# A change to a kernel

A Trainium2 kernel in Tile for eight cores. Each change is traced through the code before it is run; then its result is given, and at the end why.

## The inputs

From the reference program:

~~~python
kernel_name = 'mk_seq_postln_d1_jaxref_r4_8566f2'
~~~

The reference program's inputs, by name, type and shape, before any split over the cores:

~~~text
L0_attn_q: bfloat16 [4, 2048, 256]
L0_attn_in_proj_weight: bfloat16 [768, 256]
L0_attn_in_proj_bias: bfloat16 [768]
L0_attn_out_w: bfloat16 [256, 256]
L0_attn_out_b: bfloat16 [256]
L0_attn_rel_pe: bfloat16 [129, 16]
L0_ffn_Wr: bfloat16 [8, 256]
L0_ffn_Wqkv: bfloat16 [8, 256, 384]
L0_ffn_Wo: bfloat16 [8, 128, 256]
~~~

## The kernel

This version passes the check below. Parts that the changes do not touch are left out, as marked.

~~~python
import numpy as np
import ml_dtypes
import concourse.bass as bass
import concourse.tile as tile
from concourse import mybir
from concourse.kernels.custom_comms.mesh import (
    tile_mesh_allgather_device,
    tile_mesh_alltoall_device,
)
F32 = mybir.dt.float32
F16 = mybir.dt.float16
BF = mybir.dt.bfloat16
ACTF = mybir.ActivationFunctionType
OP = mybir.AluOpType
AX = mybir.AxisListType
GROUPS = [list(range(8))]
NB = 4
L = 2048
E = 256
PITCH = 384
DELAY = 5
def input_shard_spec():
    w = ("core_a", "core_b", "hbm")
    return {"L0_ffn_Wqkv": (w, None, None), "L0_ffn_Wo": (w, None, None)}
def _dump(name, ap):
    pass
def _host_constants():
    bf = ml_dtypes.bfloat16
    c = {}
    c["identb"] = np.eye(128, dtype=np.float32).astype(bf)
    c["nidentb"] = (-np.eye(128, dtype=np.float32)).astype(bf)
    c["identf"] = np.eye(128, dtype=np.float32)
    c["ident64"] = np.concatenate([np.eye(64)] * 2, 0).astype(np.float16)
    c["trib"] = np.triu(np.ones((128, 128), np.float32), 1).astype(bf)
    place = np.zeros((32, 2, 128), np.float32)
    psel = np.zeros((128, 64), np.float16)
    dmask = np.zeros((32, 2), np.float32)
    col = np.zeros((128, 2), np.float32)
    for r in range(32):
        for t in range(2):
# ... lines 41 to 51 left out
    c["iota256"] = np.tile(np.arange(256, dtype=np.float32), (128, 1)).astype(bf)
# ... lines 53 to 55 left out
    c["rope"] = np.concatenate([np.cos(ang), np.sin(ang)], -1).astype(np.float32).astype(bf)
    i = np.arange(128)
    c["causal"] = np.where(i[:, None] >= i[None], 0.0, -1e30).astype(np.float32)
    c["eye8"] = np.eye(8, dtype=np.float32)
    c["iota15"] = np.tile(np.arange(1, 16, dtype=np.float32), (128, 1))
    return c
PACKS = {
    "a32": (F32, ("identf", "cols", "place", "dmask")),
    "a16": (BF, ("identb", "nidentb", "psel", "ident64")),
    "b32": (F32, ("causal", "iota15")),
    "b16": (BF, ("trib", "iota256", "rope")),
}
class K:
    def __init__(self, tc, ins, out):
        self.tc, self.nc, self.ins, self.out = tc, tc.nc, ins, out
        self.cready = set()
    def setup(self):
        tc, nc, ins = self.tc, self.nc, self.ins
        cp = self.cp
        cc = _host_constants()
        self.pid = nc.sync.partition_id()
        pid = self.pid
        self.const = {}
        def load(pack, eng):
# ... lines 80 to 89 left out
            t = cp.tile(list(whole.shape), dt, name="c_" + pack)
# ... lines 91 to 95 left out
        self.xt0 = self.load_x(0)
        load("a16", nc.scalar)
        load("a32", nc.scalar)
        con = self.const
        self.identb, self.nidentb = con["identb"], con["nidentb"]
        self.psel, self.ident64 = con["psel"].bitcast(F16), con["ident64"].bitcast(F16)
        self.identf, self.cols = con["identf"], con["cols"]
        self.pgen = self.preps()
        for _ in range(5):
            next(self.pgen)
        place = con["place"][0:32, :].rearrange("p (a c) -> p a c", a=2)
        dmask = con["dmask"][0:32, :]
        wrow = self.sp.tile([32, 3, E], BF, name="wrow")
        ip = ins["L0_attn_in_proj_weight"].rearrange("(s r) e -> r s e", s=3)
        nc.sync.dma_start(out=wrow[:], in_=ip[bass.ds(pid * 32, 32), :, :])
        rel = self.sp.tile([128, 16], BF, name="rel")
        nc.scalar.dma_start(out=rel[:], in_=ins["L0_attn_rel_pe"][1:129, :])
        r0b = self.sp.tile([128, 16], BF, name="r0b")
        nc.scalar.dma_start(out=r0b[:], in_=ins["L0_attn_rel_pe"][0:1, :].broadcast_to([128, 16]))
        brow = self.sp.tile([32, 3], BF, name="brow")
# ... lines 116 to 118 left out
        brow2 = self.sp.tile([1, 3, 32], BF, name="brow2")
# ... lines 120 to 122 left out
        ones1 = self.sp.tile([1, 128], F32, name="ones1")
        nc.vector.memset(ones1[:], 1.0)
        self.W = cp.tile([128, 2, 96], BF, name="W")
        pv = self.psm("pv", BF)
# ... lines 127 to 132 left out
        drep = self.sp.tile([128, 2, 64], F32, name="drep")
# ... lines 134 to 142 left out
        th = self.sp.tile([128, 128], F16, name="th")
        self.T = cp.tile([128, 128], F16, name="T")
        nc.vector.tensor_scalar(out=th[:], in0=pt[:, 0:128], scalar1=maskk, scalar2=None, op0=OP.mult)
        nc.vector.tensor_tensor(out=self.T[:], in0=pt[:, 0:128], in1=th[:], op=OP.subtract)
        delta = self.sp.tile([32, 1], F32, name="delta")
        nc.vector.tensor_copy(out=delta[:], in_=pt[0:32, 127:128])
        dm = self.sp.tile([32, 4, 32], F32, name="dm")
        nc.vector.memset(dm[:], 0.0)
        nc.vector.tensor_scalar(out=dm[:, :, 0:2], in0=dmask.unsqueeze(1).broadcast_to([32, 4, 2]), scalar1=delta[:], scalar2=None, op0=OP.mult)
        wf = self.sp.tile([32, E], F32, name="wf")
        nc.vector.tensor_copy(out=wf[:], in_=wrow[:, 0, :])
        bfl = self.sp.tile([32, 3], F32, name="bfl")
# ... lines 155 to 158 left out
        self.WC = cp.tile([128, 2, 2, 32], BF, name="WC")
# ... lines 160 to 163 left out
        r0rep = self.sp.tile([1, 2, 64], F32, name="r0rep")
# ... lines 165 to 175 left out
        bq2 = self.sp.tile([1, 2, 32], F32, name="bq2")
# ... lines 177 to 179 left out
        self.bias = cp.tile([128, 3], F32, name="bias")
        nc.vector.tensor_copy(out=self.bias[:], in_=pb[:, 0:3])
        self.bqv = cp.tile([128, 64], F32, name="bqv")
        nc.vector.tensor_copy(out=self.bqv[:], in_=pb[:, 64:128])
        self.band = nc.dram_tensor("band", [4 * L * PITCH], F16)
        self.qk = nc.dram_tensor("qk", [2 * 64 * L], F16)
        self.aux = nc.dram_tensor("aux", [128 * 1024], F16)
        self.rr = [cp.tile([128, 2, 4, 384], F16, name=f"rr{h}") for h in range(2)]
        for t in self.rr:
            nc.gpsimd.memset(t[:, :, :, 0:128], 0.0)
        self.mexp = [cp.tile([128, 16, 32], BF, name=f"mexp{i}") for i in range(2)]
        for t in self.mexp:
            nc.gpsimd.memset(t[:], 0.0)
        self.KTb = [cp.tile([128, L], F16, name=f"KT{i}") for i in range(2)]
        self.QTb = [cp.tile([128, L], F16, name=f"QT{i}") for i in range(2)]
# ... lines 195 to 198 left out
        self.VT = [cp.tile([128, 16, 2, 33], F16, name=f"VT{i}") for i in range(2)]
# ... lines 200 to 203 left out
    def setup2(self):
        nc, ins, cp, load = self.nc, self.ins, self.cp, self.load
        pid = self.pid
        load("b32", nc.sync)
        load("b16", nc.sync)
        con = self.const
        self.trib, self.iota, self.causal, self.iota15 = con["trib"], con["iota256"], con["causal"], con["iota15"]
        self.rope = con["rope"].rearrange("p (t c) -> p t c", t=16)
        e8 = nc.inline_tensor(self.cc["eye8"], name="cst_eye8")
        self.emask = cp.tile([128, 8], F32, name="emask")
        nc.sync.dma_start(out=self.emask[:], in_=e8[bass.ds(pid, 1), :].broadcast_to([128, 8]))
        self.iotap = cp.tile([128, 2], F32, name="iotap")
        nc.vector.tensor_copy(out=self.iotap[:, 0:1], in_=self.cols[:, 1:2])
        nc.vector.tensor_scalar(out=self.iotap[:, 1:2], in0=self.cols[:, 1:2], scalar1=128.0, scalar2=None, op0=OP.add)
        self.onesb = cp.tile([128, 128], BF, name="onesb")
        nc.vector.memset(self.onesb[:], 1.0)
        self.nhalf = cp.tile([128, 1], F32, name="nhalf")
        nc.vector.memset(self.nhalf[:], -0.5)
        ow = self.sp.tile([128, 2, E], BF, name="ow")
# ... lines 223 to 227 left out
        self.OW = cp.tile([128, 2, E], F16, name="OW")
        nc.vector.tensor_copy(out=self.OW[:], in_=pt[:, 0:512].rearrange("p (j c) -> p j c", j=2))
        obr = cp.tile([1, E], BF, name="obr")
        nc.sync.dma_start(out=obr[:], in_=ins["L0_attn_out_b"][:].unsqueeze(0))
        self.obr = obr
        wr = self.sp.tile([8, E], BF, name="wr")
        nc.sync.dma_start(out=wr[:], in_=ins["L0_ffn_Wr"][:, :])
        wrf = self.sp.tile([8, E], F32, name="wrf")
# ... lines 236 to 239 left out
        self.WR = cp.tile([128, 2, 8], F32, name="WR")
        nc.vector.tensor_copy(out=self.WR[:], in_=pr[:, 0:16].rearrange("p (j c) -> p j c", j=2))
        sq = self.sp.tile([128, 2, 8], F32, name="sq")
        nc.vector.tensor_tensor(out=sq[:], in0=self.WR[:], in1=self.WR[:], op=OP.mult)
        onesf = self.sp.tile([128, 128], F32, name="onesf")
# ... lines 245 to 248 left out
        n8 = self.sp.tile([128, 8], F32, name="n8")
        nc.vector.tensor_tensor(out=n8[:], in0=pn[:, 0:8], in1=self.emask[:], op=OP.mult)
        n1 = self.sp.tile([128, 1], F32, name="n1")
        nc.vector.tensor_reduce(out=n1[:], in_=n8[:], op=OP.add, axis=AX.X)
        half = self.sp.tile([128, 1], F32, name="half")
        nc.vector.memset(half[:], 0.5)
        bnd = self.sp.tile([128, 1], F32, name="bnd")
        nc.gpsimd.tensor_tensor(out=bnd[:], in0=n1[:], in1=half[:], op=OP.pow)
        self.lo0 = cp.tile([128, 1], F32, name="lo0")
# ... lines 258 to 260 left out
        for k in range(6):
            s = cp.tile([128, 1], F32, name=f"step{k}")
            nc.vector.tensor_scalar(out=s[:], in0=self.lo0[:], scalar1=-2.0 / 16 ** (k + 1), scalar2=None, op0=OP.mult)
            iw = cp.tile([128, 15], F32, name=f"iw{k}")
# ... lines 265 to 267 left out
        self.th0 = cp.tile([128, 15], F32, name="th0")
        nc.vector.tensor_scalar(out=self.th0[:], in0=self.iw[0][:], scalar1=self.lo0[:], scalar2=None, op0=OP.add)
        self.wqkv = cp.tile([128, 2, 384], BF, name="wqkv")
        nc.sync.dma_start(out=self.wqkv[:], in_=ins["L0_ffn_Wqkv"][0].rearrange("(j p) c -> p j c", p=128))
        self.wo = cp.tile([128, E], BF, name="wo")
        nc.sync.dma_start(out=self.wo[:], in_=ins["L0_ffn_Wo"][0])
    def psm(self, name, dt=F32):
        return self.pm.tile([128, 512 if dt is F32 else 1024], dt, name=name, tag="misc")
    def preps(self):
        for b in range(NB):
            yield from self.prep(b)
    def load_x(self, b):
        xt = self.ap.tile([128, 16, E], BF, name="xtok", tag="xtok", bufs=1)
        for i in range(2):
            self.nc.sync.dma_start(out=xt[:, 8 * i : 8 * i + 8, :],
                                   in_=self.ins["L0_attn_q"][b, 1024 * i : 1024 * i + 1024].rearrange("(t p) e -> p t e", p=128))
        return xt
    def prep(self, b):
# ... lines 286 to 288 left out
        xT = ap.tile([128, 2, L], BF, name="xT", tag="xT", bufs=1)
# ... lines 290 to 299 left out
        KT, QT = self.KTb[b % 2], self.QTb[b % 2]
        self.KT[b], self.QT[b] = KT, QT
        HL = ap.tile([128, 2, 1024], F16, name="HL", tag="HL", bufs=1)
        H = HL[:, 0, :]
# ... lines 304 to 321 left out
        ext = self.wp.tile([128, 2], F16, name="ext", tag="ext")
        for i, op in enumerate((OP.max, OP.min)):
            e1 = self.wp.tile([128, 512], F16, name="e1", tag="e1", bufs=1)
# ... lines 325 to 327 left out
            e2 = self.wp.tile([128, 1], F32, name="e2", tag="e2")
# ... lines 329 to 334 left out
        ex2 = self.wp.tile([128, 2, 32], F32, name="ex2", tag="ex2")
        nc.vector.tensor_copy(out=ex2[:], in_=pe[:, 0:128].rearrange("p (a t c) -> p a t c", a=2, t=2)[:, :, 1, :])
        exb = self.wp.tile([128, 2, 32], F32, name="exb", tag="exb")
# ... lines 338 to 340 left out
        VT = self.VT[b % 2]
        mexp = self.mexp[b % 2]
        for i in range(2):
# ... lines 344 to 348 left out
            qv = self.wp.tile([128, 8, 64], F32, name="qv", tag="qv", bufs=1)
# ... lines 350 to 355 left out
            g1 = self.wp.tile([128, 8, 32], F32, name="g1", tag="g1", bufs=1)
            g2 = self.wp.tile([128, 8, 32], F32, name="g2", tag="g2", bufs=1)
# ... lines 358 to 360 left out
            gm = self.wp.tile([128, 8, 2], F32, name="gm", tag="gm")
# ... lines 362 to 373 left out
        A = ap.tile([128, 2, 512], F16, name="A", tag="A", bufs=1)
# ... lines 375 to 384 left out
        for m in range(4):
            C = self.C[b][m] = ap.tile([128, 2, 8, 320], F16, name="C", tag="C", bufs=4)
            for h in range(2):
                rr = self.rr[h]
                p = self.psm("prr")
                for t in range(4):
                    tt = 4 * m + t
                    nc.tensor.matmul(p[:, 128 * t : 128 * t + 128], QT[64 * h : 64 * h + 48, 128 * tt : 128 * tt + 128], self.T[64 * h : 64 * h + 48, :],
                                     start=(t == 0), stop=True, skip_group_check=True)
                pv = p[:].rearrange("p (t c) -> p t c", t=4)
                hi, lo = (rr[:, s, :, 128:256] for s in range(2))
                if b == 0:
                    nc.vector.tensor_copy(out=hi, in_=pv)
                    nc.vector.tensor_tensor(out=lo, in0=pv, in1=hi, op=OP.subtract)
                else:
                    r32 = self.wp.tile([128, 4, 128], F32, name="r32", tag="r32")
                    nc.scalar.copy(out=r32[:], in_=pv)
                    nc.gpsimd.tensor_copy(out=hi, in_=r32[:])
                    nc.gpsimd.tensor_tensor(out=lo, in0=r32[:], in1=hi, op=OP.subtract)
                    yield
                yield
                for s in range(2):
                    nc.vector.tensor_copy(out=rr[:, s, :, 256:384], in_=rr[:, s, :, 255:256].broadcast_to([128, 4, 128]))
                base = (4 * h + m) * 1024 * PITCH
                nc.sync.dma_start(out=bass.AP(band, base + w0, [[PITCH, 128], [128 * PITCH, 8], [1, 384 - w0]]),
                                  in_=rr[:, :, :, w0:384].rearrange("p s t c -> p (s t) c"))
                self.cready.add((b, m)) if h else None
                nc.sync.dma_start(out=C[64 * h : 64 * h + 64].rearrange("p s t c -> p (s t) c"),
                                  in_=bass.AP(band, base + 63, [[PITCH - 1, 64], [64 * PITCH, 16], [1, 320]]))
                yield
    def scores(self, b, m, k):
        nc = self.nc
        KT, QT, C = self.KT[b], self.QT[b], self.C[b]
        S = self.pst.tile([128, 2, 512], F32, name="S", tag="S")
# ... lines 419 to 425 left out
        for x, (sl, rows) in enumerate(mms):
# ... lines 427 to 437 left out
        P = self.pp.tile([128, 1024], F16, name="P", tag="P")
        nc.scalar.activation(out=P[:], in_=S[:].rearrange("p h q -> p (h q)"), func=ACTF.Exp)
        return P
    def values(self, b, m, k, P, first, last):
        nc = self.nc
        VT = self.VT[b % 2]
        if first:
            self.acc = [self.pa.tile([128, 512], F32, name=f"acc{r}", tag=f"acc{r}") for r in range(2)]
        for h in range(2):
            for qb in range(4):
                for r in range(2):
                    c0 = (qb * 2 + h) * 33
                    nc.tensor.matmul(self.acc[r][:, c0 : c0 + 33], P[64 * r : 64 * r + 64, 512 * h + 128 * qb : 512 * h + 128 * qb + 128],
                                     VT[64 * r : 64 * r + 64, k, h, :], start=(first and h == 0 and qb == 0), stop=True, skip_group_check=True)
        if not last:
            return
        if m % 2 == 0:
            self.osend[b, m // 2] = self.ap.tile([128, 8, 32], F32, name="osend", tag="osend")
        osend = self.osend[b, m // 2]
        t0 = self.wp.tile([128, 264], F32, name="t0", tag="t0")
        nc.vector.tensor_copy(out=t0[:], in_=self.acc[0][:, 0:264])
        t1 = self.wp.tile([128, 4, 2, 33], F32, name="t1", tag="t1")
        nc.vector.tensor_tensor(out=t1[:].rearrange("p a b c -> p (a b c)"), in0=self.acc[1][:, 0:264], in1=t0[:], op=OP.add)
        rl = self.wp.tile([128, 4, 2, 1], F32, name="rl", tag="rl")
        nc.vector.reciprocal(out=rl[:], in_=t1[:, :, :, 32:33])
        nc.vector.tensor_tensor(out=t1[:, :, :, 0:16], in0=t1[:, :, :, 0:16], in1=t1[:, :, :, 16:32], op=OP.add)
        so = 4 * (m % 2)
        nc.vector.tensor_tensor(out=osend[:, so : so + 4, :].rearrange("p a (h d) -> p a h d", h=2), in0=t1[:, :, :, 0:16],
                                in1=rl[:].broadcast_to([128, 4, 2, 16]), op=OP.mult)
    def main(self):
        pend = []
        for b in range(NB):
            n = 0
            for m in range(4):
                bandk = [k for k in range(16) if 4 * m - 1 <= k <= 4 * m + 4]
                order = [k for k in range(16) if k not in bandk] + bandk
                for i, k in enumerate(order):
                    P = self.scores(b, m, k)
                    done = None
                    if len(pend) == 2:
                        v = pend.pop(0)
                        self.values(*v)
                        if v[-1]:
                            done = v[:2]
                    pend.append((b, m, k, P, i == 0, i == 15))
                    yield b, n, done
                    n += 1
        for v in pend:
            self.values(*v)
    def layernorm(self, y, out):
        nc, wp = self.nc, self.wp
        st = wp.tile([128, 6], F32, name="bnst", tag="bnst")
        nc.vector.bn_stats(out=st[:], in_=y)
        mv = wp.tile([128, 2], F32, name="bnmv", tag="bnmv")
        nc.vector.bn_aggr(out=mv[:], in_=st[:])
        ve = wp.tile([128, 1], F32, name="bnve", tag="bnve")
        nc.vector.tensor_scalar(out=ve[:], in0=mv[:, 1:2], scalar1=1e-5, scalar2=None, op0=OP.add)
        rs = wp.tile([128, 1], F32, name="bnrs", tag="bnrs")
        nc.gpsimd.tensor_tensor(out=rs[:], in0=ve[:], in1=self.nhalf[:], op=OP.pow)
        nc.vector.tensor_scalar(out=out, in0=y, scalar1=mv[:, 0:1], scalar2=rs[:], op0=OP.subtract, op1=OP.mult)
    def post_x(self, b, a):
        nc, tc, fp, wp = self.nc, self.tc, self.fp, self.wp
        orecv = fp.tile([128, 8, 32], F32, name="orecv", tag="orecv")
        tile_mesh_alltoall_device(tc, orecv[:], self.osend[b, a][:], replica_groups=GROUPS)
        x0 = fp.tile([128, E], BF, name="x0", tag="x0")
        src = self.ins["L0_attn_q"][b].rearrange("(r p) e -> r p e", p=128)
        nc.sync.dma_start(out=x0[:], in_=src[bass.ds(self.pid + 8 * a, 1)].rearrange("o p e -> (o p) e"))
        for _ in range(DELAY):
            yield
        p = self.psm("po")
        for j in range(2):
            nc.tensor.transpose(p[:, 128 * j : 128 * j + 128], orecv[:, 4 * j : 4 * j + 4, :].rearrange("p r c -> p (r c)"), self.identf)
        oh = wp.tile([128, 256], F16, name="oh", tag="oh")
        ol = wp.tile([128, 256], F16, name="ol", tag="ol")
        nc.vector.tensor_copy(out=oh[:], in_=p[:, 0:256])
        nc.vector.tensor_tensor(out=ol[:], in0=p[:, 0:256], in1=oh[:], op=OP.subtract)
        yield
        p = self.psm("pj")
        for i, o in enumerate((oh, ol)):
            for j in range(2):
                nc.tensor.matmul(p[:, 0:256], o[:, 128 * j : 128 * j + 128], self.OW[:, j, :], start=(i == 0 and j == 0), stop=False)
        nc.tensor.matmul(p[:, 0:256], self.onesb[0:1, :], self.obr[:], start=False, stop=True)
        y = wp.tile([128, E], F32, name="y", tag="y")
        nc.vector.tensor_tensor(out=y[:], in0=p[:, 0:256], in1=x0[:], op=OP.add)
        x = fp.tile([128, E], F32, name="xown", tag="xown", bufs=4)
        self.layernorm(y[:], x[:])
        self.xown[b, a] = x
        yield
        p = self.psm("pxt")
        for j in range(2):
            nc.tensor.transpose(p[:, 128 * j : 128 * j + 128], x[:, 128 * j : 128 * j + 128], self.identf)
        xf = wp.tile([128, 256], F32, name="xf", tag="xf")
        nc.vector.tensor_copy(out=xf[:], in_=p[:, 0:256])
        snd = fp.tile([128, 136], F32, name="xsend", tag="xsend")
        nc.vector.tensor_copy(out=snd[:, 0:128].bitcast(BF), in_=x[:])
        yield
        p = self.psm("plg")
        for j in range(2):
            nc.tensor.matmul(p[:, 0:8], xf[:, 128 * j : 128 * j + 128], self.WR[:, j, :], start=(j == 0), stop=(j == 1))
        nc.vector.tensor_copy(out=snd[:, 128:136], in_=p[:, 0:8])
        xall = fp.tile([128, 8, 136], F32, name="xall", tag="xall")
        tile_mesh_allgather_device(tc, xall[:], snd[:], "R p f -> S p R f", replica_groups=GROUPS)
        self.xall[b, a] = xall
        for _ in range(DELAY if a else 1):
            yield
    def post_f(self, b):
        nc, tc, fp, wp = self.nc, self.tc, self.fp, self.wp
        xall = [self.xall[b, a] for a in range(2)]
        last = b == NB - 1
        lg = wp.tile([128, 16, 8], F32, name="lg", tag="lg")
        for a in range(2):
            nc.vector.tensor_tensor(out=lg[:, 8 * a : 8 * a + 8, :], in0=xall[a][:, :, 128:136],
                                    in1=self.emask[:].unsqueeze(1).broadcast_to([128, 8, 8]), op=OP.mult)
        v = wp.tile([128, 16], F32, name="v", tag="v")
        nc.vector.tensor_reduce(out=v[:], in_=lg[:], op=OP.add, axis=AX.X)
        lo, th = self.lo0, self.th0
        for k in range(6):
            ge = wp.tile([128, 15, 16], F32, name="ge", tag="ge")
            nc.vector.tensor_tensor(out=ge[:], in0=v[:].unsqueeze(1).broadcast_to([128, 15, 16]), in1=th[:].unsqueeze(2).broadcast_to([128, 15, 16]), op=OP.is_ge)
            ct = wp.tile([128, 15], BF, name="ct", tag="ct")
# ... lines 558 to 563 left out
            if k < 5:
                nxt = wp.tile([128, 15], F32, name="nxt", tag="nxt")
                nc.vector.tensor_scalar(out=nxt[:], in0=self.iw[k + 1][:], scalar1=lo[:], scalar2=None, op0=OP.add)
            ok = wp.tile([128, 15], F32, name="ok", tag="ok")
            n = wp.tile([128, 1], F32, name="nok", tag="nok")
            nc.vector.tensor_scalar(out=ok[:], in0=p[:, 0:15], scalar1=256.0, scalar2=0.0, op0=OP.is_ge, op1=OP.add, accum_out=n[:])
            if k < 5:
                th = wp.tile([128, 15], F32, name="thr", tag="thr")
                nc.vector.scalar_tensor_tensor(out=th[:], in0=n[:].broadcast_to([128, 15]), scalar=self.steps[k][:], in1=nxt[:], op0=OP.mult, op1=OP.add)
            lo2 = wp.tile([128, 1], F32, name="lo", tag="lo")
            nc.vector.scalar_tensor_tensor(out=lo2[:], in0=n[:], scalar=self.steps[k][:], in1=lo[:], op0=OP.mult, op1=OP.add)
            lo = lo2
        sel = wp.tile([128, 16], BF, name="sel", tag="sel")
        nc.vector.tensor_scalar(out=sel[:], in0=v[:], scalar1=lo[:], scalar2=None, op0=OP.is_ge)
        inc = wp.tile([128, 16], F32, name="inc", tag="inc")
        nc.vector.tensor_tensor_scan(out=inc[:], data0=self.onesf16[:], data1=sel[:], initial=0.0, op0=OP.mult, op1=OP.add)
        exc = wp.tile([128, 16], BF, name="exc", tag="exc")
# ... lines 581 to 583 left out
        nc.tensor.matmul(p[:, 0:16], self.trib, sel[:], start=True, stop=False)
        nc.tensor.matmul(p[:, 0:16], self.onesb[:], exc[:], start=False, stop=True)
        sl = wp.tile([128, 16], F32, name="sl", tag="sl")
        nc.vector.scalar_tensor_tensor(out=sl[:], in0=p[:, 0:16], scalar=1.0, in1=sel[:], op0=OP.add, op1=OP.mult)
        nc.vector.tensor_scalar(out=sl[:], in0=sl[:], scalar1=-1.0, scalar2=None, op0=OP.add)
        slb = fp.tile([128, 8, 2], BF, name="slb", tag="slb")
        nc.vector.tensor_copy(out=slb[:], in_=sl[:].rearrange("p (a r) -> p r a", a=2))
        slr = fp.tile([128, 8, 2], BF, name="slr", tag="slr")
        tile_mesh_alltoall_device(tc, slr[:], slb[:], replica_groups=GROUPS)
        yield
        rg = wp.tile([128, 16, 2], BF, name="rg", tag="rg")
        nc.vector.tensor_copy(out=rg[:, :, 0], in_=v[:])
        nc.vector.tensor_tensor(out=rg[:, :, 1], in0=v[:], in1=rg[:, :, 0], op=OP.subtract)
        Sel = fp.tile([128, 16, 256], BF, name="Sel", tag="big")
        for q in range(16):
            (nc.vector if last or q % 2 else nc.gpsimd).tensor_scalar(out=Sel[:, q, :], in0=self.iota, scalar1=sl[:, q : q + 1], scalar2=None, op0=OP.is_equal)
            if q % 4 == 3 and not last:
                yield
        if not last:
            for _ in range(4):
                yield
        p = self.psm("pxg")
        for q in range(16):
            for j in range(2):
                nc.tensor.matmul(p[:, 256 * j : 256 * j + 256], xall[q // 8][:, q % 8, 64 * j : 64 * j + 64].bitcast(BF), Sel[:, q, :],
                                 start=(q == 0 and j == 0), stop=(q == 15), skip_group_check=True)
            if q % 4 == 3 and q < 15 and not last:
                yield
        XgT = fp.tile([128, 2, 256], BF, name="XgT", tag="XgT")
        nc.vector.tensor_copy(out=XgT[:], in_=p[:].rearrange("p (j c) -> p j c", j=2))
        yield
        p = self.psm("prg")
        first = True
        for s in range(2):
            for q in range(16):
                nc.tensor.matmul(p[:, 128 * s : 128 * s + 64], Sel[:, q, 128 * s : 128 * s + 128], self.rope[:, q, :], start=first, stop=True, skip_group_check=True)
                first = False
                nc.tensor.matmul(p[:, 128 * s + 64 : 128 * s + 66], Sel[:, q, 128 * s : 128 * s + 128], rg[:, q, :], start=False, stop=True, skip_group_check=True)
        cs = wp.tile([128, 2, 66], F32, name="cs", tag="cs")
        nc.vector.tensor_copy(out=cs[:], in_=p[:, 0:256].rearrange("p (s c) -> p s c", s=2)[:, :, 0:66])
        yield
        ga = wp.tile([128, 2], F32, name="ga", tag="ga")
        nc.vector.tensor_tensor(out=ga[:], in0=cs[:, :, 64], in1=cs[:, :, 65], op=OP.add)
        nc.vector.tensor_scalar(out=ga[:], in0=ga[:], scalar1=-1.0, scalar2=80.0, op0=OP.mult, op1=OP.min)
        ge2 = wp.tile([128, 2], F32, name="ge2", tag="ge2")
        nc.scalar.activation(out=ge2[:], in_=ga[:], func=ACTF.Exp)
        nc.vector.tensor_scalar(out=ge2[:], in0=ge2[:], scalar1=1.0, scalar2=None, op0=OP.add)
        QK = fp.tile([128, 2, 2, 128], BF, name="QK", tag="QK")
        V = fp.tile([128, 2, 128], BF, name="V", tag="V")
        for s in range(2):
            p = self.psm("pqkv")
            for j in range(2):
                nc.tensor.matmul(p[:, 0:384], XgT[:, j, 128 * s : 128 * s + 128], self.wqkv[:, j, :], start=(j == 0), stop=(j == 1))
            qk = p[:, 0:256].rearrange("p (x d) -> p x d", x=2)
            tc1 = wp.tile([128, 2, 2, 32], F32, name="tc1", tag="tc1")
            ts1 = wp.tile([128, 2, 2, 32], F32, name="ts1", tag="ts1")
# ... lines 640 to 649 left out
        selT = fp.tile([128, 2, 2, 8, 128], BF, name="selT", tag="big")
        for a in range(2):
# ... lines 652 to 654 left out
            for s in range(2):
                nc.vector.tensor_scalar(out=selT[:, s, a, :, :], in0=p[:].rearrange("p (e t) -> p e t", e=8),
                                        scalar1=self.iotap[:, s : s + 1], scalar2=None, op0=OP.is_equal)
            yield
        p = self.psm("pqt", BF)
        for x in range(2):
            for s in range(2):
                nc.tensor.transpose(p[:, 256 * x + 128 * s : 256 * x + 128 * s + 128], QK[:, s, x, :], self.identb)
        QKT = fp.tile([128, 2, 256], BF, name="QKT", tag="QKT")
        nc.vector.tensor_copy(out=QKT[:], in_=p[:, 0:512].rearrange("p (x c) -> p x c", x=2))
        yield
        p = self.psm("psc")
        nc.tensor.matmul(p[:, 0:128], QKT[:, 0, 0:128], QKT[:, 1, 0:128], start=True, stop=True, skip_group_check=True)
        nc.tensor.matmul(p[:, 128:384], QKT[:, 0, 128:256], QKT[:, 1, :], start=False, stop=True, skip_group_check=True)
        sm = wp.tile([128, 384], F32, name="sm", tag="sm", bufs=1)
        nc.vector.tensor_tensor(out=sm[:, 0:128], in0=p[:, 0:128], in1=self.causal, op=OP.add)
        nc.vector.tensor_copy(out=sm[:, 128:256], in_=p[:, 128:256])
        nc.vector.tensor_tensor(out=sm[:, 256:384], in0=p[:, 256:384], in1=self.causal, op=OP.add)
        mx = wp.tile([128, 2], F32, name="mx", tag="mx")
# ... lines 674 to 678 left out
        pr = wp.tile([128, 384], F32, name="pr", tag="pr", bufs=1)
        rsum = wp.tile([128, 2], F32, name="rsum", tag="rsum")
# ... lines 681 to 684 left out
        pb = wp.tile([128, 384], BF, name="pb", tag="pb")
# ... lines 686 to 691 left out
        pT = wp.tile([128, 384], BF, name="pT", tag="pT")
# ... lines 693 to 697 left out
        avT = wp.tile([128, 256], BF, name="avT", tag="avT")
        nc.vector.tensor_copy(out=avT[:], in_=p[:, 0:256])
        yield
        p = self.psm("pxp")
        for s in range(2):
            nc.tensor.matmul(p[:, 256 * s : 256 * s + 256], avT[:, 128 * s : 128 * s + 128], self.wo[:], start=(s == 0), stop=True, skip_group_check=True)
        xp = fp.tile([128, 512], BF, name="xp", tag="xp")
        nc.vector.tensor_copy(out=xp[:], in_=p[:])
        xpa = fp.tile([128, 8, 512], BF, name="xpa", tag="big")
        tile_mesh_allgather_device(tc, xpa[:], xp[:], "R p f -> S p R f", replica_groups=GROUPS)
        yield
        for _ in range(DELAY):
            yield
        for a in range(2):
            p = self.psm("pfin")
            for e in range(8):
                for s in range(2):
                    if e == 4 and s == 0 and not last:
                        yield
                    nc.tensor.matmul(p[:, 0:256], selT[:, s, a, e, :], xpa[:, e, 256 * s : 256 * s + 256], start=(e == 0 and s == 0), stop=(e == 7 and s == 1))
            y = wp.tile([128, E], F32, name="y", tag="y")
            nc.vector.tensor_tensor(out=y[:], in0=p[:, 0:256], in1=self.xown[b, a][:], op=OP.add)
            fin = fp.tile([128, E], BF, name="fin", tag="fin")
            self.layernorm(y[:], fin[:])
            fall = fp.tile([128, 8, E], BF, name="fall", tag="fall", bufs=1)
            tile_mesh_allgather_device(tc, fall[:], fin[:], "R p f -> S p R f", replica_groups=GROUPS)
            nc.sync.dma_start(out=self.out[b, 1024 * a : 1024 * a + 1024].rearrange("(r p) e -> p r e", p=128), in_=fall[:])
            yield
def _drain(*gens):
    for g in gens:
        for _ in g:
            pass
def kernel(tc, ins, outs):
    nc = tc.nc
    k = K(tc, ins, outs[0])
    PS = bass.MemoryType.PSUM
    with tc.tile_pool(name="cp", bufs=1) as k.cp, tc.tile_pool(name="ap", bufs=2) as k.ap, tc.tile_pool(
        name="wp", bufs=2
    ) as k.wp, tc.tile_pool(name="pp", bufs=5) as k.pp, tc.tile_pool(
        name="pst", bufs=2, space=PS
    ) as k.pst, tc.tile_pool(name="pa", bufs=1, space=PS) as k.pa, tc.tile_pool(name="pm", bufs=2, space=PS) as k.pm:
        k.KT, k.QT, k.C, k.osend, k.xown, k.xall = {}, {}, {}, {}, {}, {}
        with tc.tile_pool(name="sp", bufs=1) as k.sp:
# ... lines 741 to 744 left out
            k.onesf16 = k.cp.tile([128, 16], F32, name="onesf16")
            nc.vector.memset(k.onesf16[:], 1.0)
        with tc.tile_pool(name="fp", bufs=2, reuse_waits="tile") as k.fp:
            posts = []
            engines = {mybir.EngineType.PE, mybir.EngineType.Activation, mybir.EngineType.DVE}
            with tc.manual_schedule(engines=engines):
                for b, n, done in k.main():
                    if done is not None and done[1] % 2 == 1:
                        posts.append(k.post_x(done[0], done[1] // 2))
                        if done[1] == 3:
                            posts.append(k.post_f(done[0]))
                    while posts and next(posts[0], posts) is posts:
                        posts.pop(0)
                    if n % 8 in (0, 2, 3, 5, 7):
                        next(k.pgen, None)
                _drain(*posts)
                _drain(k.post_x(NB - 1, 1), k.post_f(NB - 1))
~~~

## The check

Each version is built for the chip and then run in the instruction-level simulator with its race detector on. The run must end, and the outputs must be finite and agree with the reference within bounds. A version can fail by a data race, a semaphore race, a deadlock, NaN or inf, wrong values, a read of memory that it has not written, or a refusal by the build. The simulator fills memory that was never written with NaN and refuses most reads of bytes that still belong to an earlier tile. Tile gives a tile its slot at its first write; tiles of one tag take their slots in the order in which the code first writes them, while other ready work may be reordered; a deadlock over slots is found when the kernel is built.

## Change 1, to the kernel above

~~~diff
--- before.py
+++ after.py
@@ -31,6 +31,7 @@
     c["nidentb"] = (-np.eye(128, dtype=np.float32)).astype(bf)
     c["identf"] = np.eye(128, dtype=np.float32)
     c["ident64"] = np.concatenate([np.eye(64)] * 2, 0).astype(np.float16)
+    c["identh"] = np.eye(128).astype(np.float16)
     c["trib"] = np.triu(np.ones((128, 128), np.float32), 1).astype(bf)
     place = np.zeros((32, 2, 128), np.float32)
     psel = np.zeros((128, 64), np.float16)
@@ -61,7 +62,7 @@
     return c
 PACKS = {
     "a32": (F32, ("identf", "cols", "place", "dmask")),
-    "a16": (BF, ("identb", "nidentb", "psel", "ident64")),
+    "a16": (BF, ("identb", "nidentb", "psel", "ident64", "identh")),
     "b32": (F32, ("causal", "iota15")),
     "b16": (BF, ("trib", "iota256", "rope")),
 }
@@ -99,6 +100,7 @@
         con = self.const
         self.identb, self.nidentb = con["identb"], con["nidentb"]
         self.psel, self.ident64 = con["psel"].bitcast(F16), con["ident64"].bitcast(F16)
+        self.identh = con["identh"].bitcast(F16)
         self.identf, self.cols = con["identf"], con["cols"]
         self.pgen = self.preps()
         for _ in range(5):
@@ -393,15 +395,8 @@
                                      start=(t == 0), stop=True, skip_group_check=True)
                 pv = p[:].rearrange("p (t c) -> p t c", t=4)
                 hi, lo = (rr[:, s, :, 128:256] for s in range(2))
-                if b == 0:
-                    nc.vector.tensor_copy(out=hi, in_=pv)
-                    nc.vector.tensor_tensor(out=lo, in0=pv, in1=hi, op=OP.subtract)
-                else:
-                    r32 = self.wp.tile([128, 4, 128], F32, name="r32", tag="r32")
-                    nc.scalar.copy(out=r32[:], in_=pv)
-                    nc.gpsimd.tensor_copy(out=hi, in_=r32[:])
-                    nc.gpsimd.tensor_tensor(out=lo, in0=r32[:], in1=hi, op=OP.subtract)
-                    yield
+                (nc.scalar.copy if b else nc.vector.tensor_copy)(out=hi, in_=pv)
+                nc.vector.tensor_tensor(out=lo, in0=pv, in1=hi, op=OP.subtract)
                 yield
                 for s in range(2):
                     nc.vector.tensor_copy(out=rr[:, s, :, 256:384], in_=rr[:, s, :, 255:256].broadcast_to([128, 4, 128]))
@@ -451,12 +446,14 @@
                                      VT[64 * r : 64 * r + 64, k, h, :], start=(first and h == 0 and qb == 0), stop=True, skip_group_check=True)
         if not last:
             return
-        if m % 2 == 0:
-            self.osend[b, m // 2] = self.ap.tile([128, 8, 32], F32, name="osend", tag="osend")
-        osend = self.osend[b, m // 2]
-        t0 = self.wp.tile([128, 264], F32, name="t0", tag="t0")
+        split = b == NB - 1
+        if m == 0 or (split and m == 2):
+            nh = 1 if split else 2
+            self.osend[b, m // 2] = self.ap.tile([128, 8, nh, 32], F32, name="osend", tag="osend%d" % nh, bufs=1 if nh == 2 else 2)
+        osend = self.osend[b, m // 2 if split else 0][:, :, 0 if split else m // 2, :]
+        t0 = self.wp.tile([128, 264], F32, name="t0", tag="t0", bufs=1)
         nc.vector.tensor_copy(out=t0[:], in_=self.acc[0][:, 0:264])
-        t1 = self.wp.tile([128, 4, 2, 33], F32, name="t1", tag="t1")
+        t1 = self.wp.tile([128, 4, 2, 33], F32, name="t1", tag="t1", bufs=1)
         nc.vector.tensor_tensor(out=t1[:].rearrange("p a b c -> p (a b c)"), in0=self.acc[1][:, 0:264], in1=t0[:], op=OP.add)
         rl = self.wp.tile([128, 4, 2, 1], F32, name="rl", tag="rl")
         nc.vector.reciprocal(out=rl[:], in_=t1[:, :, :, 32:33])
@@ -484,61 +481,109 @@
                     n += 1
         for v in pend:
             self.values(*v)
-    def layernorm(self, y, out):
+    def ln_stats(self, y, n):
         nc, wp = self.nc, self.wp
-        st = wp.tile([128, 6], F32, name="bnst", tag="bnst")
-        nc.vector.bn_stats(out=st[:], in_=y)
-        mv = wp.tile([128, 2], F32, name="bnmv", tag="bnmv")
-        nc.vector.bn_aggr(out=mv[:], in_=st[:])
-        ve = wp.tile([128, 1], F32, name="bnve", tag="bnve")
-        nc.vector.tensor_scalar(out=ve[:], in0=mv[:, 1:2], scalar1=1e-5, scalar2=None, op0=OP.add)
-        rs = wp.tile([128, 1], F32, name="bnrs", tag="bnrs")
-        nc.gpsimd.tensor_tensor(out=rs[:], in0=ve[:], in1=self.nhalf[:], op=OP.pow)
-        nc.vector.tensor_scalar(out=out, in0=y, scalar1=mv[:, 0:1], scalar2=rs[:], op0=OP.subtract, op1=OP.mult)
-    def post_x(self, b, a):
+        mv = wp.tile([128, n, 2], F32, name="bnmv", tag="bnmv%d" % n)
+        for i in range(n):
+            st = wp.tile([128, 6], F32, name="bnst", tag="bnst")
+            nc.vector.bn_stats(out=st[:], in_=y[:, i, :])
+            nc.vector.bn_aggr(out=mv[:, i, :], in_=st[:])
+        ve = wp.tile([128, n], F32, name="bnve", tag="bnve%d" % n)
+        nc.vector.tensor_scalar(out=ve[:], in0=mv[:, :, 1], scalar1=1e-5, scalar2=None, op0=OP.add)
+        rs = wp.tile([128, n], F32, name="bnrs", tag="bnrs%d" % n)
+        nc.gpsimd.tensor_tensor(out=rs[:], in0=ve[:], in1=self.nhalf[:].broadcast_to([128, n]), op=OP.pow)
+        return mv, rs
+    def ln_apply(self, y, n, stats, out):
+        mv, rs = stats
+        for i in range(n):
+            self.nc.vector.tensor_scalar(out=out[:, i, :], in0=y[:, i, :], scalar1=mv[:, i, 0:1], scalar2=rs[:, i : i + 1], op0=OP.subtract, op1=OP.mult)
+    def post_x(self, b, halves):
         nc, tc, fp, wp = self.nc, self.tc, self.fp, self.wp
-        orecv = fp.tile([128, 8, 32], F32, name="orecv", tag="orecv")
-        tile_mesh_alltoall_device(tc, orecv[:], self.osend[b, a][:], replica_groups=GROUPS)
-        x0 = fp.tile([128, E], BF, name="x0", tag="x0")
-        src = self.ins["L0_attn_q"][b].rearrange("(r p) e -> r p e", p=128)
-        nc.sync.dma_start(out=x0[:], in_=src[bass.ds(self.pid + 8 * a, 1)].rearrange("o p e -> (o p) e"))
+        n = len(halves)
+        tail = b == NB - 1
+        t = str(n)
+        orecv = fp.tile([128, 8, n, 32], F32, name="orecv", tag="orecv" + t, bufs=1)
+        tile_mesh_alltoall_device(tc, orecv[:].rearrange("p r a c -> p r (a c)"), self.osend[b, halves[0]][:].rearrange("p r a c -> p r (a c)"),
+                                  replica_groups=GROUPS, stream="o")
+        x0 = fp.tile([128, n, E], BF, name="x0", tag="x0" + t, bufs=1)
+        src = self.ins["L0_attn_q"][b].rearrange("(a r p) e -> r p a e", p=128, r=8)
+        nc.sync.dma_start(out=x0[:], in_=src[bass.ds(self.pid, 1), :, halves[0] : halves[0] + n, :].rearrange("o p a e -> (o p) a e"))
         for _ in range(DELAY):
             yield
-        p = self.psm("po")
-        for j in range(2):
-            nc.tensor.transpose(p[:, 128 * j : 128 * j + 128], orecv[:, 4 * j : 4 * j + 4, :].rearrange("p r c -> p (r c)"), self.identf)
-        oh = wp.tile([128, 256], F16, name="oh", tag="oh")
-        ol = wp.tile([128, 256], F16, name="ol", tag="ol")
-        nc.vector.tensor_copy(out=oh[:], in_=p[:, 0:256])
-        nc.vector.tensor_tensor(out=ol[:], in0=p[:, 0:256], in1=oh[:], op=OP.subtract)
-        yield
+        oT = wp.tile([128, 2, n, 256], F16, name="oT", tag="oT" + t, bufs=1)
+        if tail:
+            p = self.psm("po")
+            for j in range(2):
+                nc.tensor.transpose(p[:, 128 * j : 128 * j + 128], orecv[:, 4 * j : 4 * j + 4, 0, :], self.identf)
+            nc.vector.tensor_copy(out=oT[:, 0, 0, :], in_=p[:, 0:256])
+            nc.vector.tensor_tensor(out=oT[:, 1, 0, :], in0=p[:, 0:256], in1=oT[:, 0, 0, :], op=OP.subtract)
+            yield
+        else:
+            ohl = wp.tile([128, 2, n, 8, 32], F16, name="ohl", tag="ohl", bufs=1)
+            for i in range(n):
+                nc.vector.tensor_copy(out=ohl[:, 0, i], in_=orecv[:, :, i, :])
+                nc.vector.tensor_tensor(out=ohl[:, 1, i], in0=orecv[:, :, i, :], in1=ohl[:, 0, i], op=OP.subtract)
+            yield
+            yield
+            p = self.psm("po", F16)
+            for k in range(2):
+                for i in range(n):
+                    for j in range(2):
+                        nc.tensor.transpose(p[:, 512 * k + 256 * i + 128 * j : 512 * k + 256 * i + 128 * j + 128], ohl[:, k, i, 4 * j : 4 * j + 4, :], self.identh)
+            nc.vector.tensor_copy(out=oT[:].rearrange("p k i c -> p (k i c)"), in_=p[:])
+            yield
+            yield
         p = self.psm("pj")
-        for i, o in enumerate((oh, ol)):
+        pf = p[:, 0 : 256 * n].rearrange("p (i c) -> p i c", i=n)
+        for i in range(n):
+            for k in range(2):
+                for j in range(2):
+                    nc.tensor.matmul(pf[:, i, :], oT[:, k, i, 128 * j : 128 * j + 128], self.OW[:, j, :], start=(i == 0 and k == 0 and j == 0), stop=False, skip_group_check=True)
+            nc.tensor.matmul(pf[:, i, :], self.onesb[0:1, :], self.obr[:], start=False, stop=True, skip_group_check=True)
+            if i == 0 and n == 2:
+                yield
+        y = wp.tile([128, n, E], F32, name="y", tag="y" + t, bufs=1)
+        nc.vector.tensor_tensor(out=y[:], in0=pf, in1=x0[:], op=OP.add)
+        st = self.ln_stats(y, n)
+        if not tail:
+            yield
+            yield
+        x = fp.tile([128, n, E], F32, name="xown", tag="xown" + t, bufs=3 - n)
+        self.ln_apply(y, n, st, x)
+        for i in range(n):
+            self.xown[b, halves[i]] = x[:, i, :]
+        snd = fp.tile([128, n, 136], F32, name="xsend", tag="xsend" + t, bufs=1)
+        if tail:
+            yield
+        else:
+            nc.vector.tensor_copy(out=snd[:, :, 0:128].bitcast(BF), in_=x[:])
+            yield
+            yield
+        p = self.psm("pxt")
+        for i in range(n):
             for j in range(2):
-                nc.tensor.matmul(p[:, 0:256], o[:, 128 * j : 128 * j + 128], self.OW[:, j, :], start=(i == 0 and j == 0), stop=False)
-        nc.tensor.matmul(p[:, 0:256], self.onesb[0:1, :], self.obr[:], start=False, stop=True)
-        y = wp.tile([128, E], F32, name="y", tag="y")
-        nc.vector.tensor_tensor(out=y[:], in0=p[:, 0:256], in1=x0[:], op=OP.add)
-        x = fp.tile([128, E], F32, name="xown", tag="xown", bufs=4)
-        self.layernorm(y[:], x[:])
-        self.xown[b, a] = x
-        yield
-        p = self.psm("pxt")
-        for j in range(2):
-            nc.tensor.transpose(p[:, 128 * j : 128 * j + 128], x[:, 128 * j : 128 * j + 128], self.identf)
-        xf = wp.tile([128, 256], F32, name="xf", tag="xf")
-        nc.vector.tensor_copy(out=xf[:], in_=p[:, 0:256])
-        snd = fp.tile([128, 136], F32, name="xsend", tag="xsend")
-        nc.vector.tensor_copy(out=snd[:, 0:128].bitcast(BF), in_=x[:])
-        yield
+                nc.tensor.transpose(p[:, 256 * i + 128 * j : 256 * i + 128 * j + 128], x[:, i, 128 * j : 128 * j + 128], self.identf)
+        xf = wp.tile([128, n, 256], F32, name="xf", tag="y" + t, bufs=1)
+        nc.vector.tensor_copy(out=xf[:].rearrange("p i c -> p (i c)"), in_=p[:, 0 : 256 * n])
+        if tail:
+            nc.vector.tensor_copy(out=snd[:, :, 0:128].bitcast(BF), in_=x[:])
+        yield
+        if not tail:
+            yield
         p = self.psm("plg")
-        for j in range(2):
-            nc.tensor.matmul(p[:, 0:8], xf[:, 128 * j : 128 * j + 128], self.WR[:, j, :], start=(j == 0), stop=(j == 1))
-        nc.vector.tensor_copy(out=snd[:, 128:136], in_=p[:, 0:8])
-        xall = fp.tile([128, 8, 136], F32, name="xall", tag="xall")
-        tile_mesh_allgather_device(tc, xall[:], snd[:], "R p f -> S p R f", replica_groups=GROUPS)
-        self.xall[b, a] = xall
-        for _ in range(DELAY if a else 1):
+        for i in range(n):
+            for j in range(2):
+                nc.tensor.matmul(p[:, 8 * i : 8 * i + 8], xf[:, i, 128 * j : 128 * j + 128], self.WR[:, j, :], start=(i == 0 and j == 0), stop=(j == 1), skip_group_check=True)
+        nc.vector.tensor_copy(out=snd[:, :, 128:136], in_=p[:, 0 : 8 * n].rearrange("p (i c) -> p i c", i=n))
+        if not tail:
+            self.xg = fp.tile([128, 1, 8, n * 136], F32, name="xall", tag="xall", bufs=1)
+        elif halves[0] == 0:
+            self.xg = fp.tile([128, 2, 8, 136], F32, name="xall", tag="xall", bufs=1)
+        xall = self.xg[:, halves[0]]
+        tile_mesh_allgather_device(tc, xall, snd[:].rearrange("p a c -> p (a c)"), "R p f -> S p R f", replica_groups=GROUPS, stream="x")
+        for i in range(n):
+            self.xall[b, halves[i]] = xall[:, :, 136 * i : 136 * i + 136]
+        for _ in range(DELAY):
             yield
     def post_f(self, b):
         nc, tc, fp, wp = self.nc, self.tc, self.fp, self.wp
@@ -589,18 +634,15 @@
         slb = fp.tile([128, 8, 2], BF, name="slb", tag="slb")
         nc.vector.tensor_copy(out=slb[:], in_=sl[:].rearrange("p (a r) -> p r a", a=2))
         slr = fp.tile([128, 8, 2], BF, name="slr", tag="slr")
-        tile_mesh_alltoall_device(tc, slr[:], slb[:], replica_groups=GROUPS)
+        tile_mesh_alltoall_device(tc, slr[:], slb[:], replica_groups=GROUPS, stream="s")
         yield
         rg = wp.tile([128, 16, 2], BF, name="rg", tag="rg")
         nc.vector.tensor_copy(out=rg[:, :, 0], in_=v[:])
         nc.vector.tensor_tensor(out=rg[:, :, 1], in0=v[:], in1=rg[:, :, 0], op=OP.subtract)
         Sel = fp.tile([128, 16, 256], BF, name="Sel", tag="big")
         for q in range(16):
-            (nc.vector if last or q % 2 else nc.gpsimd).tensor_scalar(out=Sel[:, q, :], in0=self.iota, scalar1=sl[:, q : q + 1], scalar2=None, op0=OP.is_equal)
+            nc.vector.tensor_scalar(out=Sel[:, q, :], in0=self.iota, scalar1=sl[:, q : q + 1], scalar2=None, op0=OP.is_equal)
             if q % 4 == 3 and not last:
-                yield
-        if not last:
-            for _ in range(4):
                 yield
         p = self.psm("pxg")
         for q in range(16):
@@ -609,7 +651,7 @@
                                  start=(q == 0 and j == 0), stop=(q == 15), skip_group_check=True)
             if q % 4 == 3 and q < 15 and not last:
                 yield
-        XgT = fp.tile([128, 2, 256], BF, name="XgT", tag="XgT")
+        XgT = fp.tile([128, 2, 256], BF, name="XgT", tag="XgT", bufs=1)
         nc.vector.tensor_copy(out=XgT[:], in_=p[:].rearrange("p (j c) -> p j c", j=2))
         yield
         p = self.psm("prg")
@@ -628,7 +670,7 @@
         ge2 = wp.tile([128, 2], F32, name="ge2", tag="ge2")
         nc.scalar.activation(out=ge2[:], in_=ga[:], func=ACTF.Exp)
         nc.vector.tensor_scalar(out=ge2[:], in0=ge2[:], scalar1=1.0, scalar2=None, op0=OP.add)
-        QK = fp.tile([128, 2, 2, 128], BF, name="QK", tag="QK")
+        QK = fp.tile([128, 2, 2, 128], BF, name="QK", tag="QK", bufs=1)
         V = fp.tile([128, 2, 128], BF, name="V", tag="V")
         for s in range(2):
             p = self.psm("pqkv")
@@ -660,7 +702,7 @@
         for x in range(2):
             for s in range(2):
                 nc.tensor.transpose(p[:, 256 * x + 128 * s : 256 * x + 128 * s + 128], QK[:, s, x, :], self.identb)
-        QKT = fp.tile([128, 2, 256], BF, name="QKT", tag="QKT")
+        QKT = fp.tile([128, 2, 256], BF, name="QKT", tag="QKT", bufs=1)
         nc.vector.tensor_copy(out=QKT[:], in_=p[:, 0:512].rearrange("p (x c) -> p x c", x=2))
         yield
         p = self.psm("psc")
@@ -701,27 +743,40 @@
         p = self.psm("pxp")
         for s in range(2):
             nc.tensor.matmul(p[:, 256 * s : 256 * s + 256], avT[:, 128 * s : 128 * s + 128], self.wo[:], start=(s == 0), stop=True, skip_group_check=True)
-        xp = fp.tile([128, 512], BF, name="xp", tag="xp")
+        xp = fp.tile([128, 512], BF, name="xp", tag="xp", bufs=1)
         nc.vector.tensor_copy(out=xp[:], in_=p[:])
         xpa = fp.tile([128, 8, 512], BF, name="xpa", tag="big")
-        tile_mesh_allgather_device(tc, xpa[:], xp[:], "R p f -> S p R f", replica_groups=GROUPS)
+        tile_mesh_allgather_device(tc, xpa[:], xp[:], "R p f -> S p R f", replica_groups=GROUPS, stream="p")
         yield
         for _ in range(DELAY):
             yield
-        for a in range(2):
+        groups = ((0,), (1,)) if last else ((0, 1),)
+        for grp in groups:
+            n = len(grp)
             p = self.psm("pfin")
-            for e in range(8):
-                for s in range(2):
-                    if e == 4 and s == 0 and not last:
+            pf = p[:, 0 : 256 * n].rearrange("p (i c) -> p i c", i=n)
+            for i, a in enumerate(grp):
+                for e in range(8):
+                    for s in range(2):
+                        nc.tensor.matmul(pf[:, i, :], selT[:, s, a, e, :], xpa[:, e, 256 * s : 256 * s + 256], start=(i == 0 and e == 0 and s == 0),
+                                         stop=(e == 7 and s == 1), skip_group_check=True)
+                    if e % 2 == 1 and not last:
                         yield
-                    nc.tensor.matmul(p[:, 0:256], selT[:, s, a, e, :], xpa[:, e, 256 * s : 256 * s + 256], start=(e == 0 and s == 0), stop=(e == 7 and s == 1))
-            y = wp.tile([128, E], F32, name="y", tag="y")
-            nc.vector.tensor_tensor(out=y[:], in0=p[:, 0:256], in1=self.xown[b, a][:], op=OP.add)
-            fin = fp.tile([128, E], BF, name="fin", tag="fin")
-            self.layernorm(y[:], fin[:])
-            fall = fp.tile([128, 8, E], BF, name="fall", tag="fall", bufs=1)
-            tile_mesh_allgather_device(tc, fall[:], fin[:], "R p f -> S p R f", replica_groups=GROUPS)
-            nc.sync.dma_start(out=self.out[b, 1024 * a : 1024 * a + 1024].rearrange("(r p) e -> p r e", p=128), in_=fall[:])
+            y = wp.tile([128, n, E], F32, name="y", tag="y%d" % n, bufs=1)
+            for i, a in enumerate(grp):
+                nc.vector.tensor_tensor(out=y[:, i, :], in0=pf[:, i, :], in1=self.xown[b, a], op=OP.add)
+            st = self.ln_stats(y, n)
+            if not last:
+                yield
+                yield
+            fin = fp.tile([128, n, E], BF, name="fin", tag="fin%d" % n, bufs=1)
+            self.ln_apply(y, n, st, fin)
+            if grp[0] == 0:
+                fg = fp.tile([128, len(groups), 8, n * E], BF, name="fall", tag="fall", bufs=1)
+            fall = fg[:, grp[0]]
+            tile_mesh_allgather_device(tc, fall, fin[:].rearrange("p a c -> p (a c)"), "R p f -> S p R f", replica_groups=GROUPS, stream="f")
+            for i, a in enumerate(grp):
+                nc.sync.dma_start(out=self.out[b, 1024 * a : 1024 * a + 1024].rearrange("(r p) e -> p r e", p=128), in_=fall[:, :, E * i : E * i + E])
             yield
 def _drain(*gens):
     for g in gens:
@@ -749,13 +804,14 @@
             engines = {mybir.EngineType.PE, mybir.EngineType.Activation, mybir.EngineType.DVE}
             with tc.manual_schedule(engines=engines):
                 for b, n, done in k.main():
-                    if done is not None and done[1] % 2 == 1:
-                        posts.append(k.post_x(done[0], done[1] // 2))
-                        if done[1] == 3:
-                            posts.append(k.post_f(done[0]))
+                    if done == (NB - 1, 1):
+                        posts.append(k.post_x(NB - 1, (0,)))
+                    elif done is not None and done[1] == 3:
+                        posts.append(k.post_x(done[0], (0, 1)))
+                        posts.append(k.post_f(done[0]))
                     while posts and next(posts[0], posts) is posts:
                         posts.pop(0)
                     if n % 8 in (0, 2, 3, 5, 7):
                         next(k.pgen, None)
                 _drain(*posts)
-                _drain(k.post_x(NB - 1, 1), k.post_f(NB - 1))
+                _drain(k.post_x(NB - 1, (1,)), k.post_f(NB - 1))
~~~

### Trace

1. Hunks in order.
 - Constants: `identh`, a 128x128 float16 identity, is added to pack `a16`, and `self.identh` is a bitcast to F16.
 - `prep`: the `r32` path through GpSimd goes; `hi` comes from ScalarE (b>0) or VectorE, `lo` from VectorE. One yield per (m, h) goes for b>0.
 - `values`: `osend` becomes [128,8,nh,32], tag `osend2` (bufs 1) or `osend1` (bufs 2); `t0`, `t1` get bufs 1.
 - `layernorm` splits into `ln_stats` and `ln_apply` over n halves.
 - `post_x` takes one or two halves, with new tags by n; `xall` is one tile with bufs 1.
 - `post_f`: streams are named, all `Sel` is on VectorE, four yields go, several tags get bufs 1, and `pfin` holds both halves in one bank for b<3.
 - `kernel`: `post_x` is queued once per batch, except twice for b=3.

2. Who writes `identh`? `_host_constants` sets it, the pack names it, and `load` copies it. `load` is left out; `psel` and `ident64` are also float16 members of the BF pack and are bitcast in the same way, so the member needs nothing new in form.

3. `prep`: `lo` is `in0=pv` (PSUM) minus `in1=hi` (SBUF). VectorE has one PSUM input, which the Trainium skill allows. ScalarE writes fp16 to SBUF, so the four-byte rule for PSUM writes does not apply. `lo` reads `hi` across engines; Tile adds that wait. The removed GpSimd path read only `r32`, so no later reader loses a producer.

4. Does the faster `prep` run into buffers still in use? Eight yields fewer per batch at 40 steps per 64 trips advance it. `C` has bufs 4, so a `prep` running too far ahead could make an in-order engine wait for scores written later. The remaining yields of `prep` are in omitted lines. The printed lines establish no such lead; the risk stays open.

5. `osend` indices. b=0: m=0 allocates under key (0,0); m=1 writes `[:, 4:8, 0, :]`; m=2 and 3 write index 1 of the same tile. All 8x2x32 columns are written before `post_x(0,(0,1))`, created at `done == (0,3)`. b=3: m=0 allocates key (3,0), m=2 key (3,1), each nh=1; m=1 and m=3 find keys 0 and 1. No unwritten part is sent.

6. Can `osend2` with one slot deadlock? Batch 1's tile is first written near n=17 of b=1. `posts` is empty when `post_x(0)` is queued at n=1, so its all-to-all is issued there. Batch 2's tile is first written near n=17 of b=2; its slot is sure to come free if `post_x(1)` starts before that, and `post_x(1)` stands behind `post_f(0)`. `post_x` yields 5+2+2+1+2+2+2+5 = 21. The printed yields of `post_f` are 1 (slr), 4 (Sel), 3 (pxg), 1, 1, 2 (selT), 1, 1 (avT), 1+5, 8 (pfin), 2, 1 = 31. That is 52 trips from b=1 n=1, and the bound is about 79. Omitted yields would have to exceed about 27. b=3 uses `osend1`, so no third reuse occurs.

7. The old order had the same deadline: with two slots, `osend[2,0]` needed `post_x(1,0)` issued, behind `post_f(0)`. The new margin is narrower but positive on the printed lines.

8. `post_x`, non-tail. `orecv` is [128,8,2,32]; both collective sides are viewed [128,8,64] with contiguous (a c). `ohl[:, 0, i]` is [128,8,32], matching `orecv[:, :, i, :]`. `psm("po", F16)` gives 1024 columns of 2 bytes, one 2 KiB bank; the columns 512k+256i+128j fill it exactly, to 1024. The output, input and identity are F16. The Trainium skill says that a 2-byte transpose lands each element at its own address when runs are even and word-aligned, and 128 columns from a multiple of 128 are so. It never accumulates, so eight in one bank are harmless. The copy into `oT` flattens (k i c) in the same order.

9. The transpose input is now [128,4,32] instead of a flattened 128 columns. In the tail, `orecv[:, 4j:4j+4, 0, :]` is too. Partition is still dim 0, and the free count is 128. Whether the builder demands two dims is not shown, so no fault follows.

10. `pj`: the start flag is set only for i=0, k=0, j=0. It clears the whole bank's bits; columns 0-255 then accumulate four products and the bias. For i=1 the first matmul finds clear bits in 256-511 and overwrites, then adds. That is the idiom of the Trainium skill's PSUM page. `plg` (columns 0-7, 8-15) and `pfin` follow the same pattern.

11. Held `misc` slots: `pj` is held over a yield and `pfin` over eight, while `prep` takes other tiles of the two-slot tag. `pxg` already stays open over three yields, in which the `n % 8` test gives at least two `prep` steps. A slot freed by its evacuation can serve the next `prep` tile. It would need `prep` to hold two at once to stall; its omitted part cannot settle that fully.

12. `y` and `xf` share tag `y2`, one slot, both n*1024 bytes. `y`'s last readers are `bn_stats` and `ln_apply`, both issued before `xf`'s first write. In `post_f`, `y` follows `xf`'s last read in `plg`. No cycle.

13. `xown2` has 1 slot, `xown1` has 2. `post_f(b)` reads `self.xown[b, a]` at its end; `posts[0]` runs alone, so `post_x(b+1)` writes only later. For b=3 the two halves take the two `xown1` slots. Closed by the generators running one after another: by `posts.pop(0)` in the loop, and by `_drain` after it.

14. `xall`: non-tail [128,1,8,272], `xall[:, :, 136*i : 136*i+136]` gives both halves, logits at 128:136. Tail: half 0 creates [128,2,8,136], half 1 uses `self.xg[:, 1]`. Between them no other `post_x` runs, so `self.xg` is still that tile. Its slot is reused only after `post_f(2)`.

15. `fall` for b=3: `fg` [128,2,8,256] is created at `grp[0] == 0`, and `fg[:, 1]` serves the second group. For b<3 `fg[:, 0]` is [128,8,512], and each output DMA takes its own 256 columns. Rows and halves agree with `1024 * a`. `x0` uses row a*1024 + r*128 + p, equal to the old `pid + 8 * a`.

16. `ln_stats`: `mv[:, :, 1]` is [128,n], `nhalf` is broadcast to [128,n], and all operands of GpSimd are in SBUF. `ln_apply` takes per-half [128,1] scalars from F32 tiles. `stream=` is a new keyword of an unseen library; its names are the same on every core.

17. Space: `fall` grows 4 KiB and `osend` 2 KiB, `ohl` adds 2 KiB; `r32` frees 4 KiB and the single-buffered tags about 6 KiB. The total cannot be formed, and the net growth is small.

18. Weighing: no printed line reaches a fault. The riskiest new access is the single-slot `osend2`, whose reuse closes on 52 printed trips against 79. What remains is pacing of `prep`, the 3-D transpose input and the library's `stream`. The forecast is a pass, with deadlock the leading alternative.

Verdict before the run: it passes the check (chance of passing: 70 in 100).

### Result

The version passed the check.

## Why change 1 passed

A near version was refused by the build:

~~~text
AssertionError: matmul: the stationary operand (lhsT) lowers to [[512, 128], [64, 4], [1, 32]], which must be a [K, M] pattern with exactly one free dimension (got 3 dims including the partition dim); slice or rearrange lhsT so its free dims merge (the compiler back end: "RHS AP can only have one free dimension")
~~~

From that version to this one (the hunks that bear on the fault; 9 others are left out):

~~~diff
--- before.py
+++ after.py
@@ -32,4 +32,5 @@
     c["identf"] = np.eye(128, dtype=np.float32)
     c["ident64"] = np.concatenate([np.eye(64)] * 2, 0).astype(np.float16)
+    c["identh"] = np.eye(128).astype(np.float16)
     c["trib"] = np.triu(np.ones((128, 128), np.float32), 1).astype(bf)
     place = np.zeros((32, 2, 128), np.float32)
@@ -62,5 +63,5 @@
 PACKS = {
     "a32": (F32, ("identf", "cols", "place", "dmask")),
-    "a16": (BF, ("identb", "nidentb", "psel", "ident64")),
+    "a16": (BF, ("identb", "nidentb", "psel", "ident64", "identh")),
     "b32": (F32, ("causal", "iota15")),
     "b16": (BF, ("trib", "iota256", "rope")),
@@ -100,4 +101,5 @@
         self.identb, self.nidentb = con["identb"], con["nidentb"]
         self.psel, self.ident64 = con["psel"].bitcast(F16), con["ident64"].bitcast(F16)
+        self.identh = con["identh"].bitcast(F16)
         self.identf, self.cols = con["identf"], con["cols"]
         self.pgen = self.preps()
@@ -509,22 +511,33 @@
         for _ in range(DELAY):
             yield
-        p = self.psm("po")
-        for i in range(n):
+        oT = wp.tile([128, 2, n, 256], F16, name="oT", tag="oT" + t, bufs=1)
+        if tail:
+            p = self.psm("po")
             for j in range(2):
-                nc.tensor.transpose(p[:, 256 * i + 128 * j : 256 * i + 128 * j + 128], orecv[:, 4 * j : 4 * j + 4, i, :], self.identf)
-        oh = wp.tile([128, n, 256], F16, name="oh", tag="oh" + t, bufs=1)
-        ol = wp.tile([128, n, 256], F16, name="ol", tag="ol" + t, bufs=1)
-        pf = p[:, 0 : 256 * n].rearrange("p (i c) -> p i c", i=n)
-        nc.vector.tensor_copy(out=oh[:], in_=pf)
-        nc.vector.tensor_tensor(out=ol[:], in0=pf, in1=oh[:], op=OP.subtract)
-        yield
-        if not tail:
+                nc.tensor.transpose(p[:, 128 * j : 128 * j + 128], orecv[:, 4 * j : 4 * j + 4, 0, :], self.identf)
+            nc.vector.tensor_copy(out=oT[:, 0, 0, :], in_=p[:, 0:256])
+            nc.vector.tensor_tensor(out=oT[:, 1, 0, :], in0=p[:, 0:256], in1=oT[:, 0, 0, :], op=OP.subtract)
+            yield
+        else:
+            ohl = wp.tile([128, 2, n, 8, 32], F16, name="ohl", tag="ohl", bufs=1)
+            for i in range(n):
+                nc.vector.tensor_copy(out=ohl[:, 0, i], in_=orecv[:, :, i, :])
+                nc.vector.tensor_tensor(out=ohl[:, 1, i], in0=orecv[:, :, i, :], in1=ohl[:, 0, i], op=OP.subtract)
+            yield
+            yield
+            p = self.psm("po", F16)
+            for k in range(2):
+                for i in range(n):
+                    for j in range(2):
+                        nc.tensor.transpose(p[:, 512 * k + 256 * i + 128 * j : 512 * k + 256 * i + 128 * j + 128], ohl[:, k, i, 4 * j : 4 * j + 4, :], self.identh)
+            nc.vector.tensor_copy(out=oT[:].rearrange("p k i c -> p (k i c)"), in_=p[:])
+            yield
             yield
         p = self.psm("pj")
         pf = p[:, 0 : 256 * n].rearrange("p (i c) -> p i c", i=n)
         for i in range(n):
-            for k, o in enumerate((oh, ol)):
+            for k in range(2):
                 for j in range(2):
-                    nc.tensor.matmul(pf[:, i, :], o[:, i, 128 * j : 128 * j + 128], self.OW[:, j, :], start=(i == 0 and k == 0 and j == 0), stop=False, skip_group_check=True)
+                    nc.tensor.matmul(pf[:, i, :], oT[:, k, i, 128 * j : 128 * j + 128], self.OW[:, j, :], start=(i == 0 and k == 0 and j == 0), stop=False, skip_group_check=True)
             nc.tensor.matmul(pf[:, i, :], self.onesb[0:1, :], self.obr[:], start=False, stop=True, skip_group_check=True)
             if i == 0 and n == 2:
~~~

The easiest place to break was batching two halves into one `orecv`. In [128, 8, n, 32] with n = 2, the slice `orecv[:, 4 * j : 4 * j + 4, i, :]` steps 64 elements between ranks but holds only 32 in each. Its two free dimensions therefore cannot merge. The near version passed that slice to `nc.tensor.transpose`, and its message prints exactly this pattern, `[[512, 128], [64, 4], [1, 32]]`, as the stationary operand. The deciding rule comes from the message: lhsT must have exactly one free dimension after lowering.

This version first writes high and low fp16 parts into `ohl`, [128, 2, n, 8, 32], with the half ahead of the rank. In `ohl[:, k, i, 4 * j : 4 * j + 4, :]` the rank step is 32, equal to the inner count, so the pattern merges to 128 adjacent elements. `identh` serves these fp16 transposes. The tail keeps `orecv`, but there n = 1, so the rank step is again 32.

The passing kernel before the change was protected by its [128, 8, 32] `orecv` and `rearrange("p r c -> p (r c)")`. The eight transposes fill columns 0 to 1023 of one 2 KiB bank; by the PSUM page a 2-byte transpose overwrites, and such aligned even runs land at their own addresses. The simulator pass does not settle the chip; not run there.

The trace in hindsight. The forecast was right, but the decisive place, step 9, was left open: "Whether the builder demands two dims is not shown". The strides were not computed; 32 against 64 separates this version from the refused one.
Step 3 is false: "The removed GpSimd path read only `r32`". Its second instruction also read `in1=hi`; the conclusion stands.
Step 11 is false: "at least two `prep` steps". Three trips with residues 4, 5, 6 give one.
Step 6 recounts correctly: 21 + 31 = 52.
Steps 4, 6 and 11 rested partly on omitted lines of `prep` or `post_f`. The pass settles for the build and the simulator that `osend2`, the `prep` pacing, the `misc` slots, the space and `stream=` hold.

To carry over. When a change adds an inner batch axis to a tile that feeds a matmul or transpose as the stationary operand, compute the slice's strides: without `perf_mode=DoubleRow`, its free dimensions must merge into one.
